# A change to a kernel

A Trainium2 kernel in Tile. Each change is traced through the code before it is run; then its result is given, and at the end why.

## The inputs

From the reference program:

~~~python
kernel_name = 'mk_seq_postln_d4_jaxref_r8_ac17f0'
~~~

The reference program's inputs, by name, type and shape:

~~~text
L0_attn_x: float32 [8, 256, 128]
L0_attn_ig_w: float32 [8, 16, 16]
L0_attn_ig_b: float32 [8, 16]
L0_attn_ag_w: float32 [8, 16, 16]
L0_attn_ag_b: float32 [8, 16]
L0_attn_a_param: float32 [128]
L0_ffn_wqkv: float32 [2, 128, 1536]
L0_ffn_q_scale: float32 [2, 64]
L0_ffn_k_scale: float32 [2, 64]
L0_ffn_wo: float32 [2, 512, 128]
L0_ffn_ln_g: float32 [2, 128]
L0_ffn_ln_b: float32 [2, 128]
L0_ffn_w1: float32 [2, 128, 682]
L0_ffn_b1: float32 [2, 682]
L0_ffn_w2: float32 [2, 341, 128]
L0_ffn_b2: float32 [2, 128]
L1_attn_W_in: float32 [128, 512]
L1_attn_conv_w: float32 [256, 1, 4]
L1_attn_conv_b: float32 [256]
L1_attn_W_xproj: float32 [256, 33]
L1_attn_w_dt: float32 [256]
L1_attn_b_dt: float32 [256]
L1_attn_A_log: float32 [256, 16]
L1_attn_D_param: float32 [256]
L1_attn_W_out: float32 [256, 128]
L1_ffn_w_router: float32 [128, 32]
L1_ffn_w_gate: float32 [32, 128, 128]
L1_ffn_w_up: float32 [32, 128, 128]
L1_ffn_w_down: float32 [32, 128, 128]
L2_attn_la_wqs: float32 [16, 128, 64]
L2_attn_la_wks: float32 [16, 128, 64]
L2_attn_la_wvs: float32 [16, 128, 64]
L2_attn_la_pw: float32 [1024, 128]
L2_attn_la_pb: float32 [128]
L2_attn_la_g: float32 [128]
L2_attn_la_b: float32 [128]
L2_attn_lf_w1: float32 [128, 512]
L2_attn_lf_b1: float32 [512]
L2_attn_lf_w2: float32 [512, 128]
L2_attn_lf_b2: float32 [128]
L2_attn_lf_g: float32 [128]
L2_attn_lf_b: float32 [128]
L2_attn_sa_wqs: float32 [16, 128, 64]
L2_attn_sa_wks: float32 [16, 128, 64]
L2_attn_sa_wvs: float32 [16, 128, 64]
L2_attn_sa_pw: float32 [1024, 128]
L2_attn_sa_pb: float32 [128]
L2_attn_sa_g: float32 [128]
L2_attn_sa_b: float32 [128]
L2_attn_pf_w1: float32 [128, 512]
L2_attn_pf_b1: float32 [512]
L2_attn_pf_w2: float32 [512, 128]
L2_attn_pf_b2: float32 [128]
L2_attn_pf_g: float32 [128]
L2_attn_pf_b: float32 [128]
L2_ffn_router_w: float32 [8, 128]
L2_ffn_rg: float32 [8, 128, 512]
L2_ffn_ru: float32 [8, 128, 512]
L2_ffn_rd: float32 [8, 512, 128]
L2_ffn_sg: float32 [128, 1024]
L2_ffn_su: float32 [128, 1024]
L2_ffn_sd: float32 [1024, 128]
L3_attn_w_qkv: float32 [128, 384]
L3_attn_w_o: float32 [128, 128]
L3_attn_log_xi: float32 [16]
L3_ffn_weight: float32 [128, 128]
L3_ffn_alpha: float32 [1]
L3_ffn_bias: float32 [128]
~~~

## The kernel

This version passes the check below. Parts that the changes do not touch are left out, as marked.

~~~python
from contextlib import ExitStack, contextmanager
import numpy as np
import concourse.bass as bass
import concourse.tile as tile
from concourse import mybir
from concourse.masks import make_identity
from concourse._compat import with_exitstack
F32 = mybir.dt.float32
BF = mybir.dt.bfloat16
I32 = mybir.dt.int32
AF = mybir.ActivationFunctionType
ALU = mybir.AluOpType
AX = mybir.AxisListType
PSUM = bass.MemoryType.PSUM
DRAM = bass.MemoryType.DRAM
P = 128
B = 8
S = 256
T = B * S
NT = T // P
EPS = 1e-5
NEG = -1.0e30
_V = {}
def _vcols():
    n = 0
    def add(name, k=1):
        nonlocal n
        _V[name] = n
        n += k
# ... lines 30 to 50 left out
    add("lxi", 16)
    add("alpha")
    add("bias")
    _V["n"] = n
_vcols()
_C = {}
_M = {}
def _tables():
    f = np.float32
    cols, n = [], 0
    def add(name, a):
        nonlocal n
        a = np.asarray(a, f)
        _C[name] = (n, n + a.shape[1])
        n += a.shape[1]
        cols.append(a)
# ... lines 67 to 73 left out
    sc = np.power(base[None, :], power[:, None]).astype(f)
    sc = np.concatenate([sc, sc], -1)
    cos, sin = np.cos(fr), np.sin(fr)
    sgn = np.concatenate([-np.ones(32, f), np.ones(32, f)])[None, :]
    tiles = lambda a: a.reshape(2, P, 64).transpose(1, 0, 2).reshape(P, P)
    add("rot", np.concatenate([tiles(a) for a in (cos * sc * f(2048.0), sin * sc * sgn * f(2048.0), cos / sc * f(256.0), sin / sc * sgn * f(256.0))], 1))
    inv3 = np.power(f(10000.0), -(np.arange(0, 8, 2, dtype=f) / f(8)))
    th = t[:, None] * inv3[None, :]
    c3, s3 = np.cos(th), np.sin(th)
    cc, ss = np.ones((P, S), f), np.zeros((P, S), f)
    for h in range(16):
        if (h % 4) >> 1 & 1:
            for m in range(4):
                for odd in range(2):
                    cc[8 * h + 2 * m + odd] = c3[:, m]
                    ss[8 * h + 2 * m + odd] = s3[:, m] if odd else -s3[:, m]
    add("c3", cc)
    add("s3", ss)
    i = np.arange(P)[:, None]
    add("dist", np.concatenate([abs(i - np.arange(P)[None]), abs(i + P - np.arange(S)[None])], 1))
    r = np.zeros((P, 4), f)
# ... lines 95 to 97 left out
    add("iota32", np.tile(np.arange(32, dtype=f) - 32, (P, 1)))
    add("iota8", np.tile(np.arange(8, dtype=f) - 8, (P, 1)))
# ... lines 100 to 103 left out
    mcols, m = [], 0
    def madd(name, a):
        nonlocal m
        a = np.asarray(a, f)
        _M[name] = (m, m + a.shape[1])
        m += a.shape[1]
        mcols.append(a)
    def mask(bad):
        return np.where(bad, f(NEG), f(0))
    k0, k1 = np.arange(P)[None], np.arange(S)[None]
    w = i % 64
    madd("band", np.concatenate([mask((i < k0) | (i > k0 + 64)), mask((k0 < w) | (k0 > w + 64))], 1))
    madd("causal", np.concatenate([mask(i < k0), mask(i + P < k1)], 1))
    madd("blk8", mask((i % 32) // 8 != k0[:, :32] // 8))
    madd("upto", (i <= k0).astype(f))
    _M["n"] = m
    return np.concatenate(cols, 1), np.concatenate(mcols, 1)
_TABLES = _tables()
def _layout(d):
# ... lines 123 to 126 left out
    vec = np.zeros((P, _V["n"]), f)
    def put(name, a):
        a = np.asarray(a).reshape(-1)
        k = (a.size + P - 1) // P
        for j in range(k):
            part = a[j * P : (j + 1) * P]
            vec[: part.size, _V[name] + j] = part
# ... lines 134 to 151 left out
    for m in ("lf", "pf"):
        for n in ("b1", "b2", "g", "b"):
            put(f"{m}_{n}", d[f"L2_attn_{m}_{n}"])
    put("lxi", np.repeat(d["L3_attn_log_xi"], P))
    put("alpha", np.repeat(d["L3_ffn_alpha"], P))
    put("bias", d["L3_ffn_bias"])
    out["vec"] = vec
    out["cst"], out["msk"] = _TABLES
# ... lines 160 to 165 left out
    def chunks(w):
        k = (w.shape[0] + P - 1) // P
        a = np.zeros((k * P, w.shape[1]), f)
        a[: w.shape[0]] = w
        return a.reshape(k, P, -1).transpose(1, 0, 2).reshape(P, -1)
# ... lines 171 to 195 left out
    return {k: np.ascontiguousarray(v) for k, v in out.items()}
def interleave(gens, depth, lag):
    gens, live, t0 = list(gens), [], 0.0
    while gens or live:
        while gens and len(live) < depth:
            live.append([t0, gens.pop(0)])
            t0 += lag
        g = min(live, key=lambda g: g[0])
        try:
            g[0] += next(g[1])
        except StopIteration:
            live.remove(g)
            t0 = g[0]
class _Kernel:
    def __init__(self, ctx, tc, ins, out):
        self.tc, self.nc, self.ins, self.out = tc, tc.nc, ins, out
        nc = self.nc
        pool = lambda name, bufs=1, **kw: ctx.enter_context(tc.tile_pool(name=name, bufs=bufs, **kw))
        self.pool = pool
        self.const = const = pool("const")
        self.xs = pool("xs", 2)
# ... lines 217 to 220 left out
        self.w0 = self.scope.enter_context(tc.tile_pool(name="w0", bufs=1)).tile([P, 2, n], F32, name="w_local")
        self.x = self.xs.tile([P, T], F32, tag="x", name="x_in")
        nc.sync.dma_start(self.x, ins["x"])
        self.wg = const.tile([P, 2, P], F32, name="wg")
        nc.sync.dma_start(self.wg, ins["wg"].rearrange("p (a b) -> p a b", a=2))
        self.vec = const.tile([P, _V["n"]], F32, name="vec")
        nc.sync.dma_start(self.vec, ins["vec"])
        ncst = _C["start"][0]
        self.cst = const.tile([P, ncst], F32, name="cst")
        nc.sync.dma_start(self.cst, ins["cst"][:, :ncst])
        self.msk = const.tile([P, _M["n"]], BF, name="msk")
        nc.gpsimd.dma_start(self.msk, ins["msk"])
        self.ident = const.tile([P, P], F32, name="ident")
        make_identity(nc, self.ident)
        self.identb = const.tile([P, P], BF, name="identb")
        nc.vector.tensor_copy(self.identb, self.ident)
        self.mean = const.tile([P, P], F32, name="mean")
        nc.gpsimd.memset(self.mean, 1.0 / P)
        self.onesb = const.tile([P, P], BF, name="onesb")
# ... lines 240 to 242 left out
        self.w1 = const.tile([P, ins["w1"].shape[1]], F32, name="w1")
        nc.sync.dma_start(self.w1, ins["w1"])
        self.w3 = const.tile([P, ins["w3"].shape[1]], F32, name="w3")
        nc.sync.dma_start(self.w3, ins["w3"])
    def v(self, name, j=0, n=1):
        c = _V[name] + j
        return self.vec[:, c : c + n]
    def c(self, name):
        a, b = _C[name]
        return self.cst[:, a:b]
    def m(self, name):
        a, b = _M[name]
        return self.msk[:, a:b]
    @contextmanager
    def banks(self, **tags):
        with self.tc.tile_pool(name="ps", bufs=1, space=PSUM) as self.ps:
            self.tags = tags
            yield
    def psum(self, tag="M", name="ps"):
        return self.ps.tile([P, 512], F32, tag=tag, name=name, bufs=self.tags[tag])
    def mm(self, out, lhsT, rhs, start=True, stop=True):
        return self.nc.tensor.matmul(out, lhsT, rhs, start=start, stop=stop)
    def exp_ln(self):
        i = self.nc.scalar.preload_act_table_set("natural_log_exp_and_others")
        self.tc.keep_in_program_order(i)
    def layernorm(self, pool, src, dst, g=None, b=None, eps=EPS, tag="ln", view=None):
        nc = self.nc
        n = src.shape[-1]
        mean = self.psum(name="ln_mean")[:, :n]
        self.mm(mean, self.mean, src)
        xc = pool.tile([P, n], F32, tag=tag + "xc", name="ln_xc")
        nc.vector.tensor_sub(xc, src, mean)
        sq = pool.tile([P, n], F32, tag=tag + "sq", name="ln_sq")
        nc.scalar.activation(sq, xc, AF.Square)
        var = self.psum(name="ln_var")[:, :n]
        self.mm(var, self.mean, sq)
        rs = pool.tile([P, n], F32, tag=tag + "rs", name="ln_rs")
        nc.scalar.activation(rs, var, AF.Ln, bias=eps)
        nc.scalar.activation(rs, rs, AF.Exp, scale=-0.5)
        view = view or (lambda a: a)
        if g is None:
            nc.vector.tensor_mul(dst, view(xc), view(rs))
        else:
            nc.vector.tensor_mul(xc, xc, rs)
            nc.vector.tensor_scalar(dst, view(xc), g, b, ALU.mult, ALU.add)
    def softmax(self, small, work, sc, groups, keys, tag):
        nc = self.nc
        nm = small.tile([P, groups], F32, tag="nm", name="nm")
        nc.vector.tensor_reduce(nm, sc, AX.X, ALU.max, negate=True)
        e = work.tile([P, groups, keys], F32, tag=tag, name="e")
        sm = small.tile([P, groups], F32, tag="sm", name="sm")
        for g in range(groups):
            nc.scalar.activation(e[:, g, :], sc[:, g, :], AF.Exp, bias=nm[:, g : g + 1], accum_out=sm[:, g : g + 1])
        rc = small.tile([P, groups], F32, tag="rc", name="rc")
        nc.vector.reciprocal(rc, sm)
        return e, rc
    def transposed(self, work, src, tag="pt"):
        pt = self.psum("B", "pt")
        for j in range(4):
            self.nc.tensor.transpose(pt[:, j * P : (j + 1) * P], src[:, j * P : (j + 1) * P], self.ident)
        sb = work.tile([P, 4, P], F32, tag=tag, name="ptsb")
        self.nc.any.tensor_copy(sb.rearrange("p a b -> p (a b)"), pt)
        return sb
    def rglru(self):
        nc, tc = self.nc, self.tc
        x = self.x
        y = self.xs.tile([P, T], F32, tag="x", name="x_rglru")
        with tc.tile_pool(name="l0", bufs=1) as w, tc.tile_pool(name="l0t", bufs=2) as wk:
            c1 = self.softplus(w, self.v("apar"), 1, "sp")
            nc.vector.tensor_scalar(c1, c1, -8.0, None, ALU.mult)
            c2 = w.tile([P, 1], F32, name="c2")
            nc.vector.tensor_scalar(c2, c1, 2.0, None, ALU.mult)
            start = w.tile([P, T], F32, name="start")
            nc.scalar.dma_start(start, self.ins["cst"][:, _C["start"][0] : _C["start"][1]])
            cont = w.tile([P, T], F32, name="cont")
            nc.gpsimd.memset(cont, 1.0)
            nc.gpsimd.memset(cont.rearrange("p (b s) -> p b s", b=B)[:, :, 0:1], 0.0)
            sh = w.tile([P, B, S], F32, name="sh")
            nc.gpsimd.memset(sh[:, :, 0:1], 0.0)
            gx = w.tile([P, T], F32, name="gx")
            ga = w.tile([P, T], F32, name="ga")
# ... lines 324 to 337 left out
            pp = w.tile([P, T], F32, name="pp")
# ... lines 339 to 350 left out
    def softplus(self, pool, src, n, tag, scale=1.0, bias=0.0):
        nc = self.nc
        e = pool.tile([P, n], F32, tag=tag + "e", name="sp_e")
        nc.scalar.activation(e, src, AF.Abs, scale=scale, bias=bias)
        nc.scalar.activation(e, e, AF.Exp, scale=-1.0)
        l = pool.tile([P, n], F32, tag=tag + "l", name="sp_l")
        nc.scalar.activation(l, e, AF.Ln, bias=1.0)
        t = pool.tile([P, n], F32, tag=tag + "t", name="sp_t")
# ... lines 359 to 361 left out
        nc.scalar.activation(t, src, AF.Relu, scale=scale, bias=bias)
        nc.vector.tensor_add(l, l, t)
        return l
    def shift(self, dst, src):
        nc = self.nc
        nc.gpsimd.tensor_copy(dst[0:64, :], src[0:64, :])
        nc.gpsimd.memset(dst[64:P, 0:1], 0.0)
        nc.vector.tensor_copy(dst[64:P, 1:S], src[64:P, 0 : S - 1])
    def local_qk(self, l, h, w, rot, work, small, pools):
        nc = self.nc
        ss = small.tile([P, 4, 8], F32, tag="ss", name="ss")
        rn = small.tile([P, 4, 8], F32, tag="rn", name="rn")
        ts = []
        for n in range(2):
            for t in range(2):
                ps = self.psum("Q", "qk")
                self.mm(ps, h[:, t * P : (t + 1) * P], w[:, l, 512 * n : 512 * (n + 1)])
                sq = work.tile([P, 8, 64], F32, tag="qsq", name="qsq")
                nc.scalar.activation(sq.rearrange("p a b -> p (a b)"), ps, AF.Square)
                nc.vector.tensor_reduce(ss[:, 2 * n + t, :], sq, AX.X, ALU.add)
                t1 = work.tile([P, 8, 64], F32, tag="t1", name="t1", bufs=3)
                t2 = work.tile([P, 8, 2, 32], F32, tag="t2", name="t2", bufs=3)
# ... lines 384 to 397 left out
            dst = pools.tile([P, 4, S], F32, tag="qk"[n], name="qk"[n])
# ... lines 399 to 419 left out
    def local_attention(self, l, h, w, rot, work, small, pools):
        nc = self.nc
        q, k, rn = yield from self.local_qk(l, h, w, rot, work, small, pools)
        v = pools.tile([P, 3, 512], F32, tag="v", name="v")
# ... lines 424 to 428 left out
        ot = pools.tile([P, 4, S], F32, tag="ot", name="ot")
        parts = (((0, P, 0, 0),), ((128, 64, 64, 1), (192, 64, 128, 2)))
        for t in range(2):
# ... lines 432 to 442 left out
            for j, sc in enumerate(scs):
                rq = rn[:, t, :].rearrange("p (g j) -> p j g", j=2)[:, j, :]
                nm = small.tile([P, 4], F32, tag="nm", name="nm")
                nc.vector.tensor_reduce(nm, sc, AX.X, ALU.max, negate=True)
                nc.vector.tensor_tensor(nm, nm, rq, ALU.mult)
                e = work.tile([P, 4, P], F32, tag="e", name="e", bufs=3)
                sm = small.tile([P, 4], F32, tag="sm", name="sm")
# ... lines 450 to 453 left out
                rc = small.tile([P, 4], F32, tag="rc", name="rc")
# ... lines 455 to 469 left out
    def local_block(self, l, x, w, rot, work, small, pools):
        nc = self.nc
        wo = w[:, l, 1536:2048].rearrange("p (c f) -> p c f", c=4)
        w1 = w[:, l, 2048:2730]
        w2 = w[:, l, 2730:3114].rearrange("p (c f) -> p c f", c=3)
        h = work.tile([P, S], F32, tag="h", name="h", bufs=3)
        self.shift(h, x)
        yield 1.0
        ot = yield from self.local_attention(l, h, w, rot, work, small, pools)
        ps = self.psum("M", "wo")
        for c in range(4):
            self.mm(ps[:, 0:S], wo[:, c, :], ot[:, c, :], c == 0, c == 3)
        x2 = work.tile([P, S], F32, tag="x2", name="x2", bufs=3)
        nc.vector.tensor_add(x2, ps[:, 0:S], x)
        h2 = work.tile([P, S], F32, tag="h2", name="h2")
# ... lines 485 to 488 left out
        ge = work.tile([P, 3, S], F32, tag="ge", name="ge")
        size = lambda c: min(P, 341 - c * P)
        gs = [self.psum("M", "g") for _ in range(2)]
# ... lines 492 to 498 left out
        ps = self.psum("M", "a")
# ... lines 500 to 505 left out
        ps = self.psum("M", "w2")
# ... lines 507 to 509 left out
        x3 = work.tile([P, S], F32, tag="x3", name="x3", bufs=3)
# ... lines 511 to 513 left out
    def local(self):
        nc, tc = self.nc, self.tc
        w = self.w0
        y = self.xs.tile([P, T], F32, tag="x", name="x_local")
        with (
            tc.tile_pool(name="lo1", bufs=1) as one,
            tc.tile_pool(name="lo", bufs=2) as work,
            tc.tile_pool(name="los", bufs=6) as small,
            tc.tile_pool(name="lop", bufs=2) as pools,
        ):
            rot = one.tile([P, 2, 4, 2, 64], F32, name="rot")
            scales = one.tile([P, 2, 4, 64], F32, name="scales")
# ... lines 526 to 530 left out
            def one_sequence(b):
                x = x0 = self.x[:, bass.ts(b, S)]
                for l in range(2):
                    x = yield from self.local_block(l, x, w, rot, work, small, pools)
                s = work.tile([P, S], F32, tag="h2", name="s")
                nc.vector.tensor_add(s, x, x0)
                self.layernorm(work, s, y[:, bass.ts(b, S)])
                yield 5.0
# ... lines 539 to 544 left out
        self.wf = self.fw.tile([P, 2, 1024], F32, name="w_ffn")
        nc.sync.dma_start(self.wf.rearrange("p l f -> p (l f)"), self.ins["wf"])
    def mamba(self):
# ... lines 548 to 551 left out
        y = self.xs.tile([P, T], F32, tag="x", name="x_mamba")
        with (
            tc.tile_pool(name="ma1", bufs=1) as one,
            tc.tile_pool(name="ma", bufs=2) as work,
            tc.tile_pool(name="mas", bufs=3) as scan,
        ):
            na = one.tile([P, 32], F32, name="na")
# ... lines 559 to 561 left out
            for i in range(4):
                d = one.tile([P, 2, S], F32, name=f"da{i}")
# ... lines 564 to 566 left out
            for i in range(4):
                cs = bass.ts(i, 512)
                xb = self.x[:, cs]
                xp = work.tile([P, 2, 2, S + 3], F32, tag="xp", name="xp")
                nc.gpsimd.memset(xp[:, :, :, 0:3], 0.0)
                sz = work.tile([P, 2, 512], F32, tag="sz", name="sz")
                xc = work.tile([P, 2, 512], F32, tag="xc", name="xc")
# ... lines 574 to 589 left out
                xs = work.tile([33, 512], F32, tag="xs", name="xs")
                nc.any.tensor_copy(xs, ps[0:33, :])
                def spread(row, tag):
                    ps = self.psum(tag, "spread")
                    self.mm(ps, self.ident[0:33, row : row + 1].to_broadcast([33, P]), xs)
                    return ps
# ... lines 596 to 598 left out
                u = work.tile([P, 2, 512], F32, tag="u", name="u")
# ... lines 600 to 604 left out
                for n in range(16):
                    bn = spread(1 + n, "A")
                    cn = spread(17 + n, "B")
                    for c in range(2):
# ... lines 609 to 612 left out
                        db = scan.tile([P, 512], F32, tag="db", name="db")
                        nc.vector.tensor_mul(db, u[:, c, :], bn)
                        hs = scan.tile([P, 512], F32, tag="hs", name="hs")
# ... lines 616 to 618 left out
                yg = work.tile([P, 2, 512], F32, tag="yg", name="yg")
# ... lines 620 to 625 left out
                s = work.tile([P, 512], F32, tag="s", name="s")
# ... lines 627 to 629 left out
    def first_best(self, pool, lg, iota, ne, tag):
# ... lines 631 to 633 left out
        mx = pool.tile([P, NT], F32, name=tag + "mx")
        nc.vector.tensor_reduce(mx, lg, AX.X, ALU.max)
        oh = pool.tile(shp, F32, name=tag + "oh")
        nc.vector.tensor_tensor(oh, lg, mx.unsqueeze(2).to_broadcast(shp), ALU.is_equal)
        nc.vector.tensor_tensor(oh, oh, io, ALU.mult)
        ix = pool.tile([P, NT], F32, name=tag + "ix")
# ... lines 640 to 642 left out
    def places(self, pool, sel, ne):
        nc = self.nc
        shp = [P, NT, ne]
        sb = pool.tile(shp, BF, name="selb")
# ... lines 647 to 653 left out
        pre = pool.tile(shp, F32, name="pre")
# ... lines 655 to 659 left out
    def slots(self, pool, pos_all, oh, ix, ne, cap, tag):
        nc = self.nc
        nc_rows = ne * cap
        t = pool.tile([P, NT, ne], F32, name=tag + "t")
        nc.vector.tensor_mul(t, pos_all, oh)
        pos = pool.tile([P, NT], F32, name=tag + "pos")
        nc.vector.tensor_reduce(pos, t, AX.X, ALU.add)
        ok = pool.tile([P, NT], F32, name=tag + "ok")
        nc.vector.tensor_scalar(ok, pos, float(cap), None, ALU.is_le)
        sl = pool.tile([P, NT], F32, name=tag + "sl")
        nc.vector.tensor_scalar(sl, ix, float(cap), float(nc_rows - 1), ALU.mult, ALU.add)
        nc.vector.tensor_add(sl, sl, pos)
        sc = pool.tile([P, NT], F32, name=tag + "sc")
        nc.vector.tensor_scalar(sc, ok, -100000.0, 100000.0, ALU.mult, ALU.add)
        nc.vector.tensor_add(sc, sc, sl)
        put = pool.tile([P, NT], I32, name=tag + "put")
        nc.vector.tensor_copy(put, sc)
        nc.vector.tensor_scalar(sl, sl, float(nc_rows - 1), None, ALU.min)
        get = pool.tile([P, NT], I32, name=tag + "get")
        nc.vector.tensor_copy(get, sl)
        return put, get, ok
    def token_rows(self, pool):
        rows = pool.tile([P, NT, P], F32, name="rows")
        for g in range(4):
            ps = self.psum("B", "rows")
            for j in range(4):
                self.nc.tensor.transpose(ps[:, j * P : (j + 1) * P], self.x[:, bass.ts(4 * g + j, P)], self.ident)
            self.nc.any.tensor_copy(rows[:, 4 * g : 4 * g + 4, :].rearrange("p a b -> p (a b)"), ps)
        return rows
    def dispatch(self, pool, rows, puts, nrows, name):
        nc = self.nc
        nb = nrows // P
        buf = self.dram.tile([nrows, P], F32, name=name)
        zero = pool.tile([P, nb, P], F32, name="zero")
        nc.gpsimd.memset(zero, 0.0)
        nc.sync.dma_start(buf.rearrange("(p a) d -> p a d", p=P), zero)
        for put in puts:
# ... lines 697 to 708 left out
        bt = pool.tile([P, nrows], F32, name="bt")
# ... lines 710 to 715 left out
    def gather(self, pool, buf, get, t, tag):
        r = pool.tile([P, P], F32, tag=tag, name="got")
        self.nc.gpsimd.indirect_dma_start(
            out=r,
            out_offset=None,
            in_=buf,
            in_offset=bass.IndirectOffsetOnAxis(ap=get[:, t : t + 1], axis=0),
        )
        return r
    def moe1(self):
        nc, tc = self.nc, self.tc
        E, CAP = 32, 80
        router = self.w1[:, 834:866]
        x = self.x
        y = self.xs.tile([P, T], F32, tag="x", name="x_moe1")
        def weights(g):
            w = self.wmoe.tile([P, 3, 4, P], F32, tag="w", name="w_moe1")
            for k, n in enumerate(("gate", "up", "down")):
                nc.sync.dma_start(w[:, k], self.ins[f"e1{n}"][4 * g : 4 * g + 4].rearrange("e h f -> h e f"))
            return w
        ws = [weights(g) for g in range(3)]
        with (
            tc.tile_pool(name="m1", bufs=1) as one,
            tc.tile_pool(name="m1w", bufs=3) as work,
            tc.tile_pool(name="raw", bufs=1) as raw,
        ):
            wr = raw.tile([P, 2, 4096], F32, name="w_attn")
# ... lines 743 to 747 left out
            lg = one.tile([P, NT, E], F32, name="lg")
# ... lines 749 to 754 left out
            gate = one.tile([P, NT], F32, name="gate")
# ... lines 756 to 761 left out
            ybuf = self.dram.tile([E * CAP, P], F32, name="ybuf1")
            yv = ybuf.rearrange("(e c) d -> c e d", c=CAP)
            for g in range(E // 4):
# ... lines 765 to 770 left out
                sg = work.tile([P, 4 * CAP], F32, tag="sg", name="sg")
# ... lines 772 to 776 left out
                ys = work.tile([CAP, 4, P], F32, tag="ys", name="ys")
# ... lines 778 to 780 left out
            for i in range(4):
# ... lines 782 to 788 left out
                s = work.tile([P, 512], F32, tag="s", name="s")
# ... lines 790 to 792 left out
    def fold(self, w, name, pool):
        nc = self.nc
        wqt, wkt, wvt, pw = (w[:, 1024 * j : 1024 * (j + 1)].rearrange("p (c f) -> p c f", c=8) for j in range(4))
        kq = pool.tile([P, 16, P], F32, name=name + "_kq")
        vp = pool.tile([P, 4, 4, P], F32, name=name + "_vp")
# ... lines 798 to 810 left out
        ps = self.psum(name="less")
        for c in range(8):
            self.mm(ps[:, :P], wvt[:, c, :], pw[:, c, :], c == 0, c == 7)
        res = pool.tile([P, P], F32, name=name + "_res")
        nc.vector.tensor_sub(res, self.ident, ps[:, :P])
        bias = pool.tile([P, P], F32, name=name + "_bias")
        nc.vector.tensor_scalar(bias, self.ident, self.v(name + "_pb"), None, ALU.mult)
        return kq, vp, res, bias
    def fold_layers(self, w):
        nc = self.nc
        self.ones = self.fw.tile([P, P], F32, name="ones")
        nc.gpsimd.memset(self.ones, 1.0)
        self.fws, self.fbs = [], []
        for l, (a, m) in enumerate((("la", "lf"), ("sa", "pf"))):
            self.fws.append(self.fold(w[:, l, :], a, self.fw))
            fb = self.fw.tile([P, P], F32, name=m + "_bias")
            nc.vector.tensor_scalar(fb, self.ident, self.v(m + "_b2"), None, ALU.mult)
            self.fbs.append(fb)
    def normed(self, ps, work, small, tag):
        nc = self.nc
        st = small.tile([P, 2, 6], F32, tag="st", name="st")
        mv = small.tile([P, 2, 2], F32, tag="mv", name="mv")
# ... lines 833 to 835 left out
        rs = small.tile([P, 2], F32, tag="rs", name="rs")
        nc.scalar.activation(rs, mv[:, :, 1], AF.Ln, bias=EPS)
        nc.scalar.activation(rs, rs, AF.Exp, scale=-0.5)
        z = work.tile([P, 2, P], F32, tag=tag, name="z")
# ... lines 840 to 842 left out
    def by_channel(self, z):
        zt = self.psum("B", "zt")
        for t in range(2):
            self.nc.tensor.transpose(zt[:, t * P : (t + 1) * P], z[:, t, :], self.ident)
        return zt[:, :S]
    def mha(self, x, fw, mask, name, work, small, pools):
        nc = self.nc
        kq, vp, res, bias = fw
        kp = []
        for g in range(4):
            k = pools.tile([P, 4, S], F32, tag="kp", name="kp", bufs=8)
# ... lines 854 to 861 left out
        rows = [slice(32 * c, 32 * c + 32) for c in range(4)]
        es = []
        for t in range(2):
# ... lines 865 to 873 left out
            nm = small.tile([P, 16], F32, tag="nm", name="nm")
            nc.vector.tensor_reduce(nm, sc3, AX.X, ALU.max)
            e = work.tile([P, 16, 32], F32, tag="e", name="e", bufs=4)
            nc.vector.tensor_tensor(e, sc3, nm.unsqueeze(2).to_broadcast([P, 16, 32]), ALU.subtract)
            nc.scalar.activation(e, e, AF.Exp)
            sm = small.tile([P, 16], F32, tag="sm", name="sm")
            nc.vector.tensor_reduce(sm, e, AX.X, ALU.add)
            rc = small.tile([P, 16], F32, tag="rc", name="rc")
# ... lines 882 to 886 left out
        for t in range(2):
            v = pools.tile([P, 4, 4, P], F32, tag="vs", name="vs", bufs=3)
# ... lines 889 to 909 left out
    def ffn(self, x, w, name, bias, work, small):
# ... lines 911 to 913 left out
        h = work.tile([P, 4, S], F32, tag="fh", name="fh")
# ... lines 915 to 932 left out
    def chunked(self):
        nc, tc = self.nc, self.tc
        w = self.wf
        y = self.xs.tile([P, T], F32, tag="x", name="x_chunked")
# ... lines 937 to 940 left out
        with (
            tc.tile_pool(name="ch", bufs=3) as work,
            tc.tile_pool(name="chs", bufs=6) as small,
            tc.tile_pool(name="chp", bufs=2) as pools,
        ):
            def affine(z, name, tag, view=None):
                zt = self.by_channel(z)
                x = work.tile([P, S], F32, tag=tag, name="x_" + name)
                src, dst = view(zt, x) if view else (zt, x)
                nc.vector.tensor_scalar(dst, src, self.v(name + "_g"), self.v(name + "_b"), ALU.mult, ALU.add)
                return x
            def one_sequence(b):
                cs = bass.ts(b, S)
                xb = self.x[:, cs]
                z = yield from self.mha(xb, self.fws[0], None, "la", work, small, pools)
                x1 = affine(z, "la", "x1")
                yield 1.0
                z = yield from self.ffn(x1, w[:, 0, :], "lf", self.fbs[0], work, small)
                x2 = affine(z, "lf", "x2", there)
                yield 1.0
                z = yield from self.mha(x2, self.fws[1], self.m("blk8"), "sa", work, small, pools)
                x3 = affine(z, "sa", "x1")
                yield 1.0
                z = yield from self.ffn(x3, w[:, 1, :], "pf", self.fbs[1], work, small)
                x4 = affine(z, "pf", "x2", back)
                yield 1.0
                out = self.psum("M", "out").rearrange("p (t d) -> p t d", t=4)
                for t in range(2):
                    self.mm(out[:, t, :], x4[:, t * P : (t + 1) * P], self.ident, True, False)
                    self.mm(out[:, t, :], xb[:, t * P : (t + 1) * P], self.ident, False, True)
                z = self.normed(out[:, 0:2, :], work, small, "z")
                yield 3.0
                nc.any.tensor_copy(y[:, cs], self.by_channel(z))
                yield 1.0
            interleave([one_sequence(b) for b in range(B)], 3, 18.0)
        self.x = y
    def moe2(self):
        nc, tc = self.nc, self.tc
        E, CAP = 8, 320
        router = self.w1[:, 866:874]
        x = self.x
        y = self.xs.tile([P, T], F32, tag="x", name="x_moe2")
        def weights(e):
            w = self.wmoe.tile([P, 3, 512], F32, tag="w", name="w_moe2")
            nc.sync.dma_start(w[:, 0, :], self.ins["e2rg"][e])
            nc.sync.dma_start(w[:, 1, :], self.ins["e2ru"][e])
            nc.sync.dma_start(w[:, 2, :].rearrange("p (c h) -> p c h", c=4), self.ins["e2rd"][e].rearrange("(c p) h -> p c h", p=P))
            return w
        ws = [weights(e) for e in range(3)]
        with (
            tc.tile_pool(name="m2", bufs=1) as one,
            tc.tile_pool(name="m2w", bufs=2) as work,
        ):
            wsh = one.tile([P, 3, 1024], F32, name="w_shared")
# ... lines 995 to 997 left out
            lg = one.tile([P, NT, E], F32, name="lg")
            ps = self.psum(name="lg")
            pss = self.psum(name="ssq")
            for t in range(NT):
                sq = work.tile([P, P], F32, tag="xsq", name="xsq")
# ... lines 1003 to 1005 left out
            rs = one.tile([P, NT], F32, name="rs")
# ... lines 1007 to 1012 left out
            sel = one.tile([P, NT, E], F32, name="sel")
# ... lines 1014 to 1026 left out
            ybuf = self.dram.tile([E * CAP, P], F32, name="ybuf2")
            for e in range(E):
                w = ws.pop(0) if ws else weights(e)
                xe = bt[:, e * CAP : (e + 1) * CAP]
                h = work.tile([P, 4, CAP], F32, tag="h", name="h")
# ... lines 1032 to 1037 left out
                ys = work.tile([P, 3, P], F32, tag="ys", name="ys")
# ... lines 1039 to 1048 left out
            for i in range(4):
                cs = bass.ts(i, 512)
                acc = self.psum(name="acc")
                for c in range(8):
# ... lines 1053 to 1055 left out
                    h = work.tile([P, 512], F32, tag="sh", name="sh")
# ... lines 1057 to 1059 left out
                s = one.tile([P, 512], F32, name=f"s{i}")
# ... lines 1061 to 1063 left out
            for i in range(4):
# ... lines 1065 to 1074 left out
                nc.vector.tensor_add(s, s, ps)
                self.layernorm(work, s, y[:, cs])
        self.x = y
    def typed(self):
        nc, tc = self.nc, self.tc
        wq, wk, wv = (self.w3[:, j * P : (j + 1) * P] for j in range(3))
        wqp, wkp = (self.w3[:, 384 + j * P : 384 + (j + 1) * P] for j in range(2))
        wo = self.w3[:, 640:768]
        y = self.xs.tile([P, T], F32, tag="x", name="x_typed")
        with (
            tc.tile_pool(name="ty1", bufs=1) as one,
            tc.tile_pool(name="ty", bufs=2) as work,
            tc.tile_pool(name="tys", bufs=4) as small,
        ):
            nxi = one.tile([P, 16], F32, name="nxi")
            nc.scalar.activation(nxi, self.v("lxi", 0, 16), AF.Exp)
            nc.vector.reciprocal(nxi, nxi)
            nc.vector.tensor_scalar(nxi, nxi, -1.0, None, ALU.mult)
            dg = one.tile([P, 8, P], F32, name="dg")
            for i in range(8):
                nc.vector.tensor_scalar(dg[:, i, :], self.ident, nxi[:, 2 * i + 1 : 2 * i + 2], None, ALU.mult)
            dist, causal, sel = self.c("dist"), self.m("causal"), self.c("sel4")
            for b in range(B):
                cs = bass.ts(b, S)
                xb = self.x[:, cs]
                rot = []
                for wt, wp in ((wq, wqp), (wk, wkp)):
                    ps = self.psum()
                    self.mm(ps[:, 0:S], wt, xb)
                    self.mm(ps[:, S:512], wp, xb)
                    t1 = work.tile([P, S], F32, tag=f"t{len(rot)}", name="t1")
                    nc.vector.tensor_mul(t1, ps[:, 0:S], self.c("c3"))
                    t2 = work.tile([P, S], F32, tag="t2", name="t2")
                    nc.vector.tensor_mul(t2, ps[:, S:512], self.c("s3"))
                    nc.gpsimd.tensor_add(t1, t1, t2)
                    rot.append(t1)
                q, k = rot
                qm = work.tile([P, 4, S], F32, tag="qm", name="qm")
                for r in range(4):
                    nc.vector.tensor_scalar(qm[:, r, :], q, sel[:, r : r + 1], None, ALU.mult)
                v = work.tile([P, 2, P], F32, tag="v", name="v")
                ps = self.psum()
                for t in range(2):
                    self.mm(ps[:, t * P : (t + 1) * P], xb[:, t * P : (t + 1) * P], wv)
                nc.any.tensor_copy(v.rearrange("p a b -> p (a b)"), ps[:, 0:S])
                otr = self.psum(name="otr")
                for t in range(2):
                    keys = P * (t + 1)
                    per = 512 // keys
                    off = slice(0, P) if t == 0 else slice(P, P + S)
                    mask = causal[:, off].unsqueeze(1).to_broadcast([P, per, keys])
                    qs = slice(t * P, (t + 1) * P)
                    o = self.psum(name="o")
                    rcs = small.tile([P, 16], F32, tag="rcs", name="rcs")
                    for h0 in range(0, 16, per):
                        rows = slice(32 * (h0 // 4), 32 * (h0 // 4) + 32)
                        sc = self.psum("A", "sc").rearrange("p (g k) -> p g k", g=per)
                        self.mm(sc, self.identb, mask, True, False)
                        for g in range(per):
                            h = h0 + g
                            if h % 2:
                                self.mm(sc[:, g, :], dg[:, h // 2, :], dist[:, off], False, False)
                            self.mm(sc[:, g, :], qm[rows, h % 4, qs], k[rows, 0:keys], False, g == per - 1)
                        e, rc = self.softmax(small, work, sc, per, keys, "e")
                        nc.vector.tensor_copy(rcs[:, h0 : h0 + per], rc)
                        pt = self.transposed(work, e.rearrange("p g k -> p (g k)"))
                        for g in range(per):
                            h = h0 + g
                            for kt in range(t + 1):
                                self.mm(o[:, 8 * h : 8 * h + 8], pt[:, g * (t + 1) + kt, :], v[:, kt, 8 * h : 8 * h + 8], kt == 0, kt == t)
                    on = work.tile([P, 16, 8], F32, tag="on", name="on")
                    nc.vector.tensor_tensor(on, o[:, 0:P].rearrange("p (h d) -> p h d", h=16), rcs.unsqueeze(2).to_broadcast([P, 16, 8]), ALU.mult)
                    nc.tensor.transpose(otr[:, qs], on.rearrange("p h d -> p (h d)"), self.ident)
                ot = work.tile([P, S], F32, tag="ot", name="ot")
                nc.any.tensor_copy(ot, otr[:, 0:S])
                ps = self.psum()
                self.mm(ps[:, 0:S], wo, ot)
                s = work.tile([P, S], F32, tag="s", name="s")
                nc.vector.tensor_add(s, ps[:, 0:S], xb)
                self.layernorm(work, s, y[:, cs])
        self.x = y
    def ternary(self):
        nc, tc = self.nc, self.tc
        wt = self.w3[:, 768:896]
        with tc.tile_pool(name="te1", bufs=1) as one, tc.tile_pool(name="te", bufs=2) as work:
            ab = one.tile([P, 1], F32, name="ab")
            nc.vector.tensor_reduce(ab, wt, AX.X, ALU.add, apply_absolute_value=True)
            ps = self.psum()
            self.mm(ps[:, 0:1], self.mean, ab)
            th = one.tile([P, 1], F32, name="th")
            nc.vector.tensor_scalar(th, ps[:, 0:1], 1.0 / P, 0.7, ALU.mult, ALU.mult)
            nth = one.tile([P, 1], F32, name="nth")
            nc.vector.tensor_scalar(nth, th, -1.0, None, ALU.mult)
            lo = one.tile([P, P], F32, name="lo")
            nc.vector.tensor_scalar(lo, wt, nth, self.v("alpha"), ALU.is_lt, ALU.mult)
            we = one.tile([P, P], F32, name="we")
            nc.vector.tensor_scalar(we, wt, th, self.v("alpha"), ALU.is_gt, ALU.mult)
            nc.vector.tensor_sub(we, we, lo)
            for i in range(4):
                cs = bass.ts(i, 512)
                ps = self.psum()
                self.mm(ps, we, self.x[:, cs])
                s = work.tile([P, 512], F32, tag="s", name="s")
                nc.vector.scalar_tensor_tensor(s, ps, self.v("bias"), self.x[:, cs], ALU.add, ALU.add)
                z = work.tile([P, 512], F32, tag="z", name="z")
                self.layernorm(work, s, z)
                nc.sync.dma_start(self.out[:, cs], z)
BANKS = {"local": dict(Q=2, T=1, A=2, B=1, M=2), "chunked": dict(K=3, A=2, B=1, M=2)}
STAGES = ("rglru", "local", "mamba", "moe1", "chunked", "moe2", "typed", "ternary")
@with_exitstack
def kernel_body(ctx: ExitStack, tc: tile.TileContext, ins, out, stages=STAGES):
    k = _Kernel(ctx, tc, ins, out)
    for s in stages:
        with k.banks(**BANKS.get(s, dict(A=2, B=2, M=4))):
            getattr(k, s)()
    if stages[-1] != "ternary":
        k.nc.sync.dma_start(out, k.x)
def kernel(**inputs):
    import concourse.bacc as _bacc
    from concourse.bass_utils import run_bass_kernel_spmd as _run
    nc = _bacc.Bacc("TRN2", target_bir_lowering=False, num_devices=1)
    arrays = {f"in_{n}_dram": a for n, a in _layout(inputs).items()}
    ins = {
        n[3:-5]: nc.dram_tensor(n, a.shape, mybir.dt.from_np(a.dtype), kind="ExternalInput").ap() for n, a in arrays.items()
    }
    out = nc.dram_tensor("out_0_dram", (P, T), F32, kind="ExternalOutput").ap()
    with tile.TileContext(nc) as tc:
        kernel_body(tc, ins, out)
    r = _run(nc, [arrays], core_ids=[0])
    return np.ascontiguousarray(np.asarray(r.results[0]["out_0_dram"]).T).reshape(B, S, P)
~~~

## The check

Each version is built for the chip and then run in the instruction-level simulator with its race detector on. The run must end, and the outputs must be finite and agree with the reference within bounds. A version can fail by a data race, a semaphore race, a deadlock, NaN or inf, wrong values, a read of memory that it has not written, or a refusal by the build. The simulator fills memory that was never written with NaN and refuses most reads of bytes that still belong to an earlier tile. Tile gives a tile its slot at its first write; tiles of one tag take their slots in the order in which the code first writes them, while other ready work may be reordered; a deadlock over slots is found when the kernel is built. The race detector takes semaphore waits and drains, with what follows from them, as order. Queue order serves between TensorE's matmuls and transposes, except in the row-tile case below; on another engine it does not order a compute instruction's write after an earlier compute instruction's read, whatever the distance. It also counts as data races, when nothing orders them, two engines on one PSUM bank and 32-partition quadrant, reads included; two matmuls from different row tiles of one tiling mode into one bank and quadrant; and two Pool instructions in which different Q7 cores both read or both write the same 16 partitions, the cores being counted from each operand's start partition. A wait on an engine's compute instruction covers its earlier compute instructions. Most reads of SBUF or PSUM bytes last written under another tensor's name are refused, padding included.

## Change 1, to the kernel above

~~~diff
--- before.py
+++ after.py
@@ -48,7 +48,7 @@
         add(f"{m}_b1", 4)
         for name in ("b2", "g", "b"):
             add(f"{m}_{name}")
-    add("lxi", 16)
+    add("lxi", 2)
     add("alpha")
     add("bias")
     _V["n"] = n
@@ -90,7 +90,7 @@
     add("c3", cc)
     add("s3", ss)
     i = np.arange(P)[:, None]
-    add("dist", np.concatenate([abs(i - np.arange(P)[None]), abs(i + P - np.arange(S)[None])], 1))
+    add("place", np.where(i % 32 == 0, np.arange(S)[None] - P, 0))
     r = np.zeros((P, 4), f)
     for p in range(P):
         r[p, (p // 8) % 4] = 8.0 ** -0.5
@@ -110,10 +110,10 @@
         mcols.append(a)
     def mask(bad):
         return np.where(bad, f(NEG), f(0))
-    k0, k1 = np.arange(P)[None], np.arange(S)[None]
+    k0 = np.arange(P)[None]
     w = i % 64
     madd("band", np.concatenate([mask((i < k0) | (i > k0 + 64)), mask((k0 < w) | (k0 > w + 64))], 1))
-    madd("causal", np.concatenate([mask(i < k0), mask(i + P < k1)], 1))
+    madd("causal", mask(i < k0))
     madd("blk8", mask((i % 32) // 8 != k0[:, :32] // 8))
     madd("upto", (i <= k0).astype(f))
     _M["n"] = m
@@ -152,7 +152,7 @@
     for m in ("lf", "pf"):
         for n in ("b1", "b2", "g", "b"):
             put(f"{m}_{n}", d[f"L2_attn_{m}_{n}"])
-    put("lxi", np.repeat(d["L3_attn_log_xi"], P))
+    vec[::32, _V["lxi"] : _V["lxi"] + 2] = d["L3_attn_log_xi"].reshape(4, 4)[:, 1::2]
     put("alpha", np.repeat(d["L3_ffn_alpha"], P))
     put("bias", d["L3_ffn_bias"])
     out["vec"] = vec
@@ -1075,120 +1075,142 @@
                 nc.vector.tensor_add(s, s, ps)
                 self.layernorm(work, s, y[:, cs])
         self.x = y
+    def ternary_weights(self, pool):
+        nc = self.nc
+        wt = self.w3[:, 768:896]
+        ab = pool.tile([P, 1], F32, name="ab")
+        nc.vector.tensor_reduce(ab, wt, AX.X, ALU.add, apply_absolute_value=True)
+        ps = self.psum()
+        self.mm(ps[:, 0:1], self.mean, ab)
+        th = pool.tile([P, 1], F32, name="th")
+        nc.vector.tensor_scalar(th, ps[:, 0:1], 1.0 / P, 0.7, ALU.mult, ALU.mult)
+        nth = pool.tile([P, 1], F32, name="nth")
+        nc.vector.tensor_scalar(nth, th, -1.0, None, ALU.mult)
+        lo = pool.tile([P, P], F32, name="lo")
+        nc.vector.tensor_scalar(lo, wt, nth, self.v("alpha"), ALU.is_lt, ALU.mult)
+        we = pool.tile([P, P], F32, name="we")
+        nc.vector.tensor_scalar(we, wt, th, self.v("alpha"), ALU.is_gt, ALU.mult)
+        nc.vector.tensor_sub(we, we, lo)
+        return we
+    def typed_attention(self, xb, o, vm, decay, ones, work, small):
+        nc = self.nc
+        rot = []
+        for n in range(2):
+            ps = self.psum("M", "proj")
+            self.mm(ps[:, 0:S], self.w3[:, n * P : (n + 1) * P], xb)
+            self.mm(ps[:, S:512], self.w3[:, 384 + n * P : 384 + (n + 1) * P], xb)
+            t1 = work.tile([P, S], F32, tag="qk"[n], name="qk"[n])
+            nc.vector.tensor_mul(t1, ps[:, 0:S], self.c("c3"))
+            t2 = work.tile([P, S], F32, tag="t2", name="t2")
+            nc.vector.tensor_mul(t2, ps[:, S:512], self.c("s3"))
+            nc.gpsimd.tensor_add(t1, t1, t2)
+            rot.append(t1)
+            yield 1.5
+        q, k = rot
+        km = work.tile([P, 4, S], F32, tag="km", name="km")
+        nc.gpsimd.tensor_tensor(
+            km, k.unsqueeze(1).to_broadcast([P, 4, S]), self.c("sel4").unsqueeze(2).to_broadcast([P, 4, S]), ALU.mult
+        )
+        ps = self.psum("M", "v")
+        for t in range(2):
+            self.mm(ps[:, t * P : (t + 1) * P], xb[:, t * P : (t + 1) * P], self.w3[:, 256:384])
+            nc.vector.tensor_copy(
+                vm[:, t].rearrange("p (r x) -> p r x", r=4)[:, :, 0:P].rearrange("p r (g e) -> p r g e", g=4)[:, :, :, 0:8],
+                ps[:, t * P : (t + 1) * P].rearrange("p (g r d) -> p r g d", g=4, r=4),
+            )
+        yield 2.0
+        grp = [slice(32 * g, 32 * g + 32) for g in range(4)]
+        units = [(t, rs, gs) for t, rs in ((0, (0, 4)), (1, (0, 2)), (1, (2, 4))) for gs in ((0, 1), (2, 3))]
+        def scores(t, rs, gs):
+            qs, keys = slice(t * P, (t + 1) * P), P * (t + 1)
+            nr = rs[1] - rs[0]
+            scs = [self.psum("A", "sc").rearrange("p (r k) -> p r k", r=nr) for _ in gs]
+            for g, sc in zip(gs, scs):
+                self.mm(sc, q[grp[g], qs], km[grp[g], rs[0] : rs[1], 0:keys], True, False)
+            for g, sc in zip(gs, scs):
+                self.mm(sc[:, 1::2, :], ones[grp[g], :], decay[grp[g], rs[0] // 2 : rs[1] // 2, 0:keys], False, False)
+            for g, sc in zip(gs, scs):
+                self.mm(sc[:, :, keys - P : keys], self.identb, self.m("causal").unsqueeze(1).to_broadcast([P, nr, P]), False, True)
+            return scs
+        def attend(t, rs, gs, scs):
+            keys, nr = P * (t + 1), rs[1] - rs[0]
+            es = []
+            for sc in scs:
+                e, rc = self.softmax(small, work, sc, nr, keys, "e")
+                nc.gpsimd.tensor_tensor(e, e, rc.unsqueeze(2).to_broadcast([P, nr, keys]), ALU.mult)
+                es.append(e)
+            yield 3.0
+            pts = [self.transposed(work, e.rearrange("p g k -> p (g k)")) for e in es]
+            for j in range(4):
+                r, kt = rs[0] + j // (t + 1), j % (t + 1)
+                for g, pt in zip(gs, pts):
+                    self.mm(
+                        o[grp[g], t * P : (t + 1) * P],
+                        vm[:, kt, r * P + 32 * g : r * P + 32 * g + 32],
+                        pt[:, j, :],
+                        r == 0 and kt == 0,
+                        r == 3 and kt == t,
+                    )
+            yield 2.0
+        ahead = scores(*units[0])
+        yield 1.5
+        for i, u in enumerate(units):
+            scs = ahead
+            if i + 1 < len(units):
+                ahead = scores(*units[i + 1])
+                yield 1.0
+            yield from attend(*u, scs)
     def typed(self):
         nc, tc = self.nc, self.tc
-        wq, wk, wv = (self.w3[:, j * P : (j + 1) * P] for j in range(3))
-        wqp, wkp = (self.w3[:, 384 + j * P : 384 + (j + 1) * P] for j in range(2))
-        wo = self.w3[:, 640:768]
-        y = self.xs.tile([P, T], F32, tag="x", name="x_typed")
         with (
             tc.tile_pool(name="ty1", bufs=1) as one,
             tc.tile_pool(name="ty", bufs=2) as work,
-            tc.tile_pool(name="tys", bufs=4) as small,
+            tc.tile_pool(name="tys", bufs=6) as small,
         ):
-            nxi = one.tile([P, 16], F32, name="nxi")
-            nc.scalar.activation(nxi, self.v("lxi", 0, 16), AF.Exp)
-            nc.vector.reciprocal(nxi, nxi)
-            nc.vector.tensor_scalar(nxi, nxi, -1.0, None, ALU.mult)
-            dg = one.tile([P, 8, P], F32, name="dg")
-            for i in range(8):
-                nc.vector.tensor_scalar(dg[:, i, :], self.ident, nxi[:, 2 * i + 1 : 2 * i + 2], None, ALU.mult)
-            dist, causal, sel = self.c("dist"), self.m("causal"), self.c("sel4")
-            for b in range(B):
+            we = self.ternary_weights(one)
+            ix = one.tile([P, 2], F32, name="ix")
+            nc.scalar.activation(ix, self.v("lxi", 0, 2), AF.Exp, scale=-1.0)
+            decay = one.tile([P, 2, S], F32, name="decay")
+            for i in range(2):
+                nc.vector.tensor_scalar(decay[:, i, :], self.c("place"), ix[:, i : i + 1], None, ALU.mult)
+            ones = one.tile([P, P], F32, name="ones_typed")
+            nc.gpsimd.memset(ones, 1.0)
+            vms = []
+            for i in range(2):
+                vm = one.tile([P, 2, 544], F32, name=f"vm{i}")
+                nc.gpsimd.memset(vm, 0.0)
+                vms.append(vm)
+            def one_sequence(b):
                 cs = bass.ts(b, S)
                 xb = self.x[:, cs]
-                rot = []
-                for wt, wp in ((wq, wqp), (wk, wkp)):
-                    ps = self.psum()
-                    self.mm(ps[:, 0:S], wt, xb)
-                    self.mm(ps[:, S:512], wp, xb)
-                    t1 = work.tile([P, S], F32, tag=f"t{len(rot)}", name="t1")
-                    nc.vector.tensor_mul(t1, ps[:, 0:S], self.c("c3"))
-                    t2 = work.tile([P, S], F32, tag="t2", name="t2")
-                    nc.vector.tensor_mul(t2, ps[:, S:512], self.c("s3"))
-                    nc.gpsimd.tensor_add(t1, t1, t2)
-                    rot.append(t1)
-                q, k = rot
-                qm = work.tile([P, 4, S], F32, tag="qm", name="qm")
-                for r in range(4):
-                    nc.vector.tensor_scalar(qm[:, r, :], q, sel[:, r : r + 1], None, ALU.mult)
-                v = work.tile([P, 2, P], F32, tag="v", name="v")
-                ps = self.psum()
-                for t in range(2):
-                    self.mm(ps[:, t * P : (t + 1) * P], xb[:, t * P : (t + 1) * P], wv)
-                nc.any.tensor_copy(v.rearrange("p a b -> p (a b)"), ps[:, 0:S])
-                otr = self.psum(name="otr")
-                for t in range(2):
-                    keys = P * (t + 1)
-                    per = 512 // keys
-                    off = slice(0, P) if t == 0 else slice(P, P + S)
-                    mask = causal[:, off].unsqueeze(1).to_broadcast([P, per, keys])
-                    qs = slice(t * P, (t + 1) * P)
-                    o = self.psum(name="o")
-                    rcs = small.tile([P, 16], F32, tag="rcs", name="rcs")
-                    for h0 in range(0, 16, per):
-                        rows = slice(32 * (h0 // 4), 32 * (h0 // 4) + 32)
-                        sc = self.psum("A", "sc").rearrange("p (g k) -> p g k", g=per)
-                        self.mm(sc, self.identb, mask, True, False)
-                        for g in range(per):
-                            h = h0 + g
-                            if h % 2:
-                                self.mm(sc[:, g, :], dg[:, h // 2, :], dist[:, off], False, False)
-                            self.mm(sc[:, g, :], qm[rows, h % 4, qs], k[rows, 0:keys], False, g == per - 1)
-                        e, rc = self.softmax(small, work, sc, per, keys, "e")
-                        nc.vector.tensor_copy(rcs[:, h0 : h0 + per], rc)
-                        pt = self.transposed(work, e.rearrange("p g k -> p (g k)"))
-                        for g in range(per):
-                            h = h0 + g
-                            for kt in range(t + 1):
-                                self.mm(o[:, 8 * h : 8 * h + 8], pt[:, g * (t + 1) + kt, :], v[:, kt, 8 * h : 8 * h + 8], kt == 0, kt == t)
-                    on = work.tile([P, 16, 8], F32, tag="on", name="on")
-                    nc.vector.tensor_tensor(on, o[:, 0:P].rearrange("p (h d) -> p h d", h=16), rcs.unsqueeze(2).to_broadcast([P, 16, 8]), ALU.mult)
-                    nc.tensor.transpose(otr[:, qs], on.rearrange("p h d -> p (h d)"), self.ident)
+                o = self.psum("O", "o")[:, 0:S]
+                yield from self.typed_attention(xb, o, vms[b % 2], decay, ones, work, small)
                 ot = work.tile([P, S], F32, tag="ot", name="ot")
-                nc.any.tensor_copy(ot, otr[:, 0:S])
-                ps = self.psum()
-                self.mm(ps[:, 0:S], wo, ot)
+                nc.any.tensor_copy(ot, o)
+                ps = self.psum("M", "wo")
+                self.mm(ps[:, 0:S], self.w3[:, 640:768], ot)
                 s = work.tile([P, S], F32, tag="s", name="s")
                 nc.vector.tensor_add(s, ps[:, 0:S], xb)
-                self.layernorm(work, s, y[:, cs])
-        self.x = y
-    def ternary(self):
-        nc, tc = self.nc, self.tc
-        wt = self.w3[:, 768:896]
-        with tc.tile_pool(name="te1", bufs=1) as one, tc.tile_pool(name="te", bufs=2) as work:
-            ab = one.tile([P, 1], F32, name="ab")
-            nc.vector.tensor_reduce(ab, wt, AX.X, ALU.add, apply_absolute_value=True)
-            ps = self.psum()
-            self.mm(ps[:, 0:1], self.mean, ab)
-            th = one.tile([P, 1], F32, name="th")
-            nc.vector.tensor_scalar(th, ps[:, 0:1], 1.0 / P, 0.7, ALU.mult, ALU.mult)
-            nth = one.tile([P, 1], F32, name="nth")
-            nc.vector.tensor_scalar(nth, th, -1.0, None, ALU.mult)
-            lo = one.tile([P, P], F32, name="lo")
-            nc.vector.tensor_scalar(lo, wt, nth, self.v("alpha"), ALU.is_lt, ALU.mult)
-            we = one.tile([P, P], F32, name="we")
-            nc.vector.tensor_scalar(we, wt, th, self.v("alpha"), ALU.is_gt, ALU.mult)
-            nc.vector.tensor_sub(we, we, lo)
-            for i in range(4):
-                cs = bass.ts(i, 512)
-                ps = self.psum()
-                self.mm(ps, we, self.x[:, cs])
-                s = work.tile([P, 512], F32, tag="s", name="s")
-                nc.vector.scalar_tensor_tensor(s, ps, self.v("bias"), self.x[:, cs], ALU.add, ALU.add)
-                z = work.tile([P, 512], F32, tag="z", name="z")
-                self.layernorm(work, s, z)
-                nc.sync.dma_start(self.out[:, cs], z)
-BANKS = {"local": dict(Q=2, T=1, A=2, B=1, M=2), "chunked": dict(K=3, A=2, B=1, M=2)}
-STAGES = ("rglru", "local", "mamba", "moe1", "chunked", "moe2", "typed", "ternary")
+                yield 2.0
+                self.layernorm(work, s, s)
+                yield 4.0
+                ps = self.psum("M", "lin")
+                self.mm(ps[:, 0:S], we, s)
+                s2 = work.tile([P, S], F32, tag="s2", name="s2")
+                nc.vector.scalar_tensor_tensor(s2, ps[:, 0:S], self.v("bias"), s, ALU.add, ALU.add)
+                yield 2.0
+                self.layernorm(work, s2, s2)
+                nc.sync.dma_start(self.out[:, cs], s2)
+                yield 4.0
+            interleave([one_sequence(b) for b in range(B)], 2, 20.0)
+BANKS = {"local": dict(Q=2, T=1, A=2, B=1, M=2), "chunked": dict(K=3, A=2, B=1, M=2), "typed": dict(A=4, B=1, O=2, M=1)}
+STAGES = ("rglru", "local", "mamba", "moe1", "chunked", "moe2", "typed")
 @with_exitstack
 def kernel_body(ctx: ExitStack, tc: tile.TileContext, ins, out, stages=STAGES):
     k = _Kernel(ctx, tc, ins, out)
     for s in stages:
         with k.banks(**BANKS.get(s, dict(A=2, B=2, M=4))):
             getattr(k, s)()
-    if stages[-1] != "ternary":
-        k.nc.sync.dma_start(out, k.x)
 def kernel(**inputs):
     import concourse.bacc as _bacc
     from concourse.bass_utils import run_bass_kernel_spmd as _run
~~~

### Trace

1. Hunks, in order.
   - `_vcols`: `lxi` narrows from 16 columns to 2.
   - `_tables`: `dist` [128,384] becomes `place` [128,256]; `causal` narrows from 384 to 128 columns and `k1` goes.
   - `_layout`: `vec[::32, ...]` takes the odd-r log_xi.
   - `ternary_weights` is the old `ternary` head in its own method, one M bank.
   - `typed_attention` is new: tags q, k, t2, km, e, pt, nm, sm, rc; banks M, A, B, O; `vm`, `decay`, `ones`.
   - `typed` becomes generators at depth 2, fused with ternary, writing `out`.
   - `BANKS` gains typed A=4, B=1, O=2, M=1; `STAGES` and the tail DMA shrink.

2. Tables. `reshape(4, 4)[:, 1::2]` is (4,2), matching rows 0,32,64,96 and two columns; head h=4g+r, so column 0 is r=1 and column 1 is r=3. Other rows of `vec` are zero from `np.zeros`; exp(-0)=1 there, multiplied by `place`, which is 0 off rows 32g. `ncst = _C["start"][0]` is computed, so the shift of columns follows. The printed uses of `k1` were only in `causal`. Some `_tables` and `_layout` lines are left out; the definition of `sel4` is among them, and the old code read `self.c("sel4")` with four columns.

3. Is the decay the same function? Old: -|i-j|/xi on odd heads. New: (k-128)/xi. For allowed k ≤ i the difference is constant along a row, so softmax drops it. With `ones[grp[g], :]` as the stationary operand, the sum over 32 rows leaves row 32g alone. t=0: `sc[:, 1::2, :]` is [128,2,128] against `decay[.., 0:2, 0:128]`. t=1, rs=(2,4): [128,1,256] against `decay[.., 1:2, :]`, r=3. Scale: `km` uses `sel4`, formerly on q, and the product is bilinear. Equal.

4. Mask. At t=1 the old second block is never bad for k<128; the new one adds only at `keys - P : keys`, where i+128 < k becomes i < k0. At t=0 this spans everything. The maximum is taken after the mask, and the diagonal always stays finite.

5. PSUM flags in `sc`. The first matmul covers nr*keys = 4*128 or 2*256 = 512 columns with start; the rest accumulate on set bits. Row tiles: q and ones for one g are both 32-row tile g; identb is a full 128-row matmul, another tiling mode. Could that mix be a race? The check counts different row tiles of one tiling mode, and the previous kernel put the same mix into one bank. Two groups of a unit use two separate A tiles. Reuse of an A bank by another g goes through the DVE and ACT readers of the earlier tile, hence waits. Closed.

6. `vm` indices. The write address is r*136 + 32g + d, from `(r x)` with x=136. The read window starts at r*128 + 32g, so the value sits at offset 8r+d; the output partition is 32g+8r+d = 8h+d. Block 4r+g is unique, and 8r+8 ≤ 32, so nothing leaks into another window. The last write is 3*136+96+7 = 511 < 544. Remaining columns come from the `memset`. The source `(g r d) -> p r g d` gives three free dimensions on both sides. Tile orders the write for sequence 2 into `vms[0]` after sequence 0's matmul reads.

7. Output groups. For quadrant g, start comes at r=0, kt=0, once per t. The Trainium skill's PSUM page states that the start clears bits over the bank times the quadrants written. At t=1 it clears bits of columns 0:128 in quadrant g, whose sum must then be complete. Could the scheduler put it earlier? All of these matmuls write one bank of the tile `o`, where Tile gives two TensorE instructions queue order, so t=1's start for g=0 stays behind t=0's matmuls. Units (1,(0,2)) and (1,(2,4)) interleave g pairs, but no second start falls in one quadrant within a sum. g=0 and g=1 write partitions 0-31 and 32-63: separate quadrants, both K=128. All of `o` is written before `tensor_copy(ot, o)`.

8. The v bank: matmul t=0, DVE copy, matmul t=1 into the same bank. Tile serializes two engines within one bank, so the second matmul waits. No conflict remains.

9. Slots. PSUM totals 4+1+2+1 = 8 banks. M=1: every M tile's readers are emitted before the next yield, and in `layernorm` the mean is consumed by the subtraction before var is requested. O=2 matches depth 2; a third generator begins only after one has been emitted to its end.

10. A=4 under two sequences, each holding a current and an ahead pair: up to four pairs for two pair-slots. Is there a cycle? With four A tiles, each later pair needs the softmax of an earlier pair. That softmax is later in the code, but it needs ACT, DVE, `e` slots and slots of `nm` and `sm` in `small` (six each). The `e` slots (2) are freed by transposes of earlier units, which need B, then pt, then o, none of which needs a later A tile. Could the e order put a softmax first whose A pair lies two pairs after an unread one? Ahead-to-softmax of the following unit lasts 1.0, while a pair's own emission precedes its softmax by 2.5 at the start (1.5+1.0) and 7.0 later, so a pair overtaken by a whole other pair's life does not occur. The waiting matmuls can let ready transposes go first. No cycle is found.

11. Work tags. q, k and km have two buffers and each sequence holds one. `e`, pt: one unit takes two, written, then read without needing a third. `layernorm(work, s, s)` reads src in `tensor_sub` and writes dst last; in place is sound. `s2` is released by its DMA.

12. Engine legality. GpSimd touches `km`, `t1`, `e` and memsets, all SBUF. Matmuls pair fp32 with fp32 or bf16 with bf16, N ≤ 512, and output starts are multiples of 32. Each DVE instruction has at most one PSUM tensor.

13. Space: the work pool comes to about 40 KiB (km 8, e 4, pt 4, the rest 1 KiB tiles doubled) and `one` to about 13 KiB. The old `dg` and `qm` go, so growth is small.

14. Output: eight DMAs cover all 2048 columns. The second residual uses `s` after its norm, as the old `self.x` did. Removed barriers are only pool edges, which Tile tracks.

15. No fault was found. The riskiest access is the `vm` window with its 136 stride, closed by the block count in step 6; next is A=4 with lookahead, closed by step 10. The forecast is a pass.

Verdict before the run: it passes the check (chance of passing: 83 in 100).

### Result

The version passed the check. It also gave the right result on a Trainium2 chip.

## Why change 1 passed

A near version deadlocked:

~~~text
DeadlockException: Deadlock detected!
Tile o_13008 (needed by I-13109, InstMatmult from kernel.py::264) is waiting for a slot of tag 'O' of pool 'ps' (bufs=1); all of that tag's slots are held by o_12816.
Tile pt_13172 (needed by I-13173, InstMatmult from kernel.py::302) is waiting for a slot of tag 'B' of pool 'ps' (bufs=1); all of that tag's slots are held by pt_13165.
Tile ptsb_13170 (needed by I-13171, BassInstAnyTensorCopy from kernel.py::304) is waiting for a slot of tag 'pt' of pool 'ty' (bufs=2); all of that tag's slots are held by ptsb_13100, ptsb_13107.
[cut]
~~~

From that version to this one:

~~~diff
--- before.py
+++ after.py
@@ -1093,5 +1093,5 @@
         nc.vector.tensor_sub(we, we, lo)
         return we
-    def typed_attention(self, xb, vm, decay, ones, work, small):
+    def typed_attention(self, xb, o, vm, decay, ones, work, small):
         nc = self.nc
         rot = []
@@ -1120,5 +1120,4 @@
             )
         yield 2.0
-        o = self.psum("O", "o")
         grp = [slice(32 * g, 32 * g + 32) for g in range(4)]
         units = [(t, rs, gs) for t, rs in ((0, (0, 4)), (1, (0, 2)), (1, (2, 4))) for gs in ((0, 1), (2, 3))]
@@ -1162,5 +1161,4 @@
                 yield 1.0
             yield from attend(*u, scs)
-        return o[:, 0:S]
     def typed(self):
         nc, tc = self.nc, self.tc
@@ -1186,5 +1184,6 @@
                 cs = bass.ts(b, S)
                 xb = self.x[:, cs]
-                o = yield from self.typed_attention(xb, vms[b % 2], decay, ones, work, small)
+                o = self.psum("O", "o")[:, 0:S]
+                yield from self.typed_attention(xb, o, vms[b % 2], decay, ones, work, small)
                 ot = work.tile([P, S], F32, tag="ot", name="ot")
                 nc.any.tensor_copy(ot, o)
@@ -1205,5 +1204,5 @@
                 yield 4.0
             interleave([one_sequence(b) for b in range(B)], 2, 20.0)
-BANKS = {"local": dict(Q=2, T=1, A=2, B=1, M=2), "chunked": dict(K=3, A=2, B=1, M=2), "typed": dict(A=4, B=1, O=1, M=2)}
+BANKS = {"local": dict(Q=2, T=1, A=2, B=1, M=2), "chunked": dict(K=3, A=2, B=1, M=2), "typed": dict(A=4, B=1, O=2, M=1)}
 STAGES = ("rglru", "local", "mamba", "moe1", "chunked", "moe2", "typed")
 @with_exitstack
~~~

The easiest place to break is the tag of the attention accumulator, shared by two interleaved sequences. `interleave([one_sequence(b) for b in range(B)], 2, 20.0)` emits the second sequence's `o` matmuls before the first has reached `nc.any.tensor_copy(ot, o)`. `O=2` gives each its own bank.

In the near version `O=1`. Its message says `o_13008`, needed by matmul I-13109, waits while `o_12816` holds the only slot. `ptsb_13100` and `ptsb_13107` hold both `pt` slots; by their numbers they are likely the later sequence's and are read by that blocked matmul and the `o` matmuls behind it. `ptsb_13170`, likely the earlier sequence's, can then get no slot, so `pt_13165` keeps the single `B` bank and `pt_13172` waits. The earlier sequence never finishes `o`, and the cycle closes.

Moving `self.psum("O", "o")` is inert, since the slot comes at the first write; the `BANKS` line is what matters. The eighth bank is paid for by `M=1`, which holds because each M tile's readers are emitted before the next M tile is written. The rule comes from Tile's slot allocation and the message.

The trace in hindsight. Step 9 decided it: "O=2 matches depth 2", with every M tile read before the next.

Step 10 is false in "a pair overtaken by a whole other pair's life does not occur". With lag 20, the first sequence's fifth pair is scored at 24.5 and softmaxed at 31.5, while the second's first pair is scored at 25 and softmaxed at 27.5. Its "7.0 later" is 6.0 for the last unit. The dependence argument in that step stands without these, and the pass settles its open A-slot doubt in the build.

Step 13's "about 40 KiB" is 34: 8+4+4 plus nine 1 KiB tags doubled. Its "about 13" for `one` is about 12: `decay` 2, the two `vm` tiles 8.5, and `lo`, `we` and `ones` 1.5.

Step 2 counts the definition of `sel4` among the left-out lines, but the context of the change's diff prints the fill of the four-column `r`, which fits the use of `sel4`; only the line that would name it is not printed.

To carry over. When generators are interleaved at some depth, check that a PSUM tag whose tile lives across yields has a slot per live generator where its blocked matmuls can hold all the slots of a shared tag, such as `pt`, that the holder still needs.
